# A change to a kernel

A Trainium2 kernel in raw Bass. Each change is traced through the code before it is run; then its result is given, and at the end why.

## The inputs

The reference program's inputs, by name, type and shape:

~~~text
x: float32 [128, 128, 512]
cond_2048: float32 [128, 1024]
L0_cond_ln_g: float32 [512]
L0_cond_ln_b: float32 [512]
L0_cond_ada_w: float32 [1536, 1024]
L0_cond_ada_b: float32 [1536]
L0_cond_in_proj_w: float32 [2048, 512]
L0_cond_conv_w: float32 [1024, 4]
L0_cond_conv_b: float32 [1024]
L0_cond_x_proj_w: float32 [96, 1024]
L0_cond_dt_proj_w: float32 [1024, 64]
L0_cond_dt_proj_b: float32 [1024]
L0_cond_A_log: float32 [1024, 16]
L0_cond_D_param: float32 [1024]
L0_cond_out_proj_w: float32 [512, 1024]
~~~

## The kernel

This version passes the check below.

~~~python
from contextlib import ExitStack
import concourse.bass as bass
from concourse import mybir
P = 128
F32 = mybir.dt.float32
ALU = mybir.AluOpType
ACT = mybir.ActivationFunctionType
EPS = 1e-5
SEQS = 4
NSLOT = 8
NBC = 4
EXP_TABLES = "natural_log_exp_and_others"
def mamba_program(nc, x, cond_t, ln_g, ln_b, ada_wt, ada_b, gate_b, in_proj_wt, conv_w, conv_b, x_proj_wt,
                  dt_proj_wt, dt_proj_b, a_log, d_param, out_proj_wt, out):
    NSEQ, T, D = x.shape
    DI = conv_w.shape[0]
    N = a_log.shape[1]
    R = dt_proj_wt.shape[0]
    DC = conv_w.shape[1]
    COND = cond_t.shape[0]
    E3 = ada_wt.shape[1]
    TOK = SEQS * T
    GROUPS = NSEQ // SEQS
    KD, K, KC = D // P, DI // P, COND // P
    KH = K // 2
    STEPS = 2 * N
    PAIRS = 2 * STEPS
    UNITS = 2 * PAIRS
    XR = R + 2 * N
    assert T == P and TOK == 512 and D == 512 and K == 8 and N == 16 and XR < P and GROUPS % 2 == 0
    Z_AHEAD = 4
    PRODUCTS = {"z": KD, "conv": KD, "out": K, "xdbl": K, "dt": 1, "turn": 1}
    PLAN = {h: [] for h in range(PAIRS)}
    FILLS, END = [], {}
    def lay(fills, begin, end):
        products = [(f, j) for f in fills for j in range(PRODUCTS[f[0]])]
        for n, (f, j) in enumerate(products):
            h = begin + n * (end - begin) // len(products)
            if PLAN[h] and PLAN[h][-1][0] == f:
                PLAN[h][-1] = (f, PLAN[h][-1][1], j + 1)
            else:
                PLAN[h].append((f, j, j + 1))
            END[f] = h
        FILLS.extend(fills)
    lay([("z", 4), ("dt", 4), ("z", 5), ("dt", 5), ("z", 6), ("dt", 6), ("z", 7), ("dt", 7)], 0, 10)
    lay([("out", b) for b in range(SEQS)], 10, 24)
    AT_TURN = 24
    lay([("turn", k) for k in range(KD)], 24, 27)
    lay([("conv", e) for e in range(KH)], 27, 37)
    lay([("z", 0), ("conv", 4), ("conv", 5), ("z", 1), ("conv", 6), ("conv", 7)], 37, 50)
    lay([("z", 2)], 50, 52)
    lay([("xdbl", 0)], 53, 56)
    lay([("dt", k) for k in range(KH)], 57, 57 + KH)
    lay([("z", 3)], 61, 63)
    SILU_U, SILU_Z = 53, END["z", K - 1] + 4
    def is_next(f):
        return f[0] in ("turn", "conv", "xdbl") or f == ("dt", f[1]) and f[1] < KH or f[0] == "z" and f[1] < Z_AHEAD
    FIRST = [f for f in FILLS if f[0] != "out"]
    SETUP = [("ada", j) for j in range(2 * KD)]
    SETUP += [("turn", k) for k in range(KD)] + [("conv", e) for e in range(K)]
    SETUP += [("z", 0), ("xdbl", 0), ("z", 1)] + [("dt", k) for k in range(KH)] + [("z", 2), ("z", 3), ("gate", 0)]
    LAST = [f for f in FILLS if not is_next(f)]
    TAIL = [("out", b) for b in range(SEQS)]
    def due(g, h, first, last, kind, lag, late_lag=None):
        for f in FILLS:
            if f[0] == kind:
                at = END[f] + (late_lag if late_lag is not None and is_next(f) else lag)
                if at == h and not (first and kind == "out") and not (last and is_next(f)):
                    yield g, f[1]
                if at == h + PAIRS and not first:
                    yield before(g), f[1]
    def before(g):
        i, p = g
        return (i, p - 1) if p else (i - 1, 1)
    def after(g):
        i, p = g
        return (i + 1, 0) if p else (i, 1)
    def upto(per_group, g, extra=0):
        i, p = g
        return i * (2 * per_group) + (per_group * p + extra)
    def fill_no(g, what):
        i, p = g
        nf = len(FILLS)
        if isinstance(i, int) and i == -1:
            n = SETUP.index(what)
        elif (isinstance(i, int) and 2 * i + p == 0):
            n = len(SETUP) + FIRST.index(what)
        elif isinstance(i, int) and 2 * i + p >= GROUPS - 1:
            n = len(SETUP) + len(FIRST) + nf * (GROUPS - 2)
            n += LAST.index(what) if 2 * i + p < GROUPS else len(LAST) + TAIL.index(what)
        else:
            at = len(SETUP) + len(FIRST) + nf * (p - 1) + FILLS.index(what)
            return at % 2, i * nf + at // 2, i * (2 * nf) + at
        return n % 2, n // 2, n
    def wait(eng, sem, value):
        if isinstance(value, int) and value <= 0:
            return
        eng.wait_ge(sem, value)
    with ExitStack() as ctx:
        def sb(name, shape):
            return ctx.enter_context(nc.sbuf_tensor(name, shape, F32))
        def ps(name, shape):
            return ctx.enter_context(nc.psum_tensor(name, shape, F32))
        def sem(name):
            return ctx.enter_context(nc.semaphore(name))
        w_in = sb("w_in", [P, KD, 2 * DI])
        w_out = sb("w_out", [P, K, D])
        w_x = sb("w_x", [P, K, XR])
        w_dt = sb("w_dt", [P, DI])
        ident = sb("ident", [P, P])
        a_neg = sb("a_neg", [P, K, N])
        d_skip = sb("d_skip", [P, K])
        conv_k = sb("conv_k", [P, K, DC])
        conv_c = sb("conv_c", [P, K])
        ln_gain = sb("ln_gain", [P, KD])
        ln_bias = sb("ln_bias", [P, KD])
        ada_bias = sb("ada_bias", [P, E3 // P])
        xn_scale = sb("xn_scale", [P, KD, NSEQ])
        xn_shift = sb("xn_shift", [P, KD, NSEQ])
        act_mem = sb("act_mem", [P, 3, K, TOK])
        u = [act_mem[:, 0], act_mem[:, 1]]
        z = act_mem[:, 2]
        xs = sb("xs", [P, SEQS, D])
        xnt = sb("xnt", [P, KD, TOK])
        xdbl = sb("xdbl", [P, TOK])
        dt = sb("dt", [P, K, TOK])
        v = sb("v", [P, K, TOK])
        hbuf = sb("hbuf", [P, NSLOT, TOK])
        bc = sb("bc", [P, NBC, 2, TOK])
        gate_bc = sb("gate_bc", [P, SEQS, D])
        x_res = sb("x_res", [P, SEQS, D])
        stats = sb("stats", [P, SEQS, 6])
        moments = sb("moments", [P, SEQS, 2])
        var_eps = sb("var_eps", [P, SEQS])
        rstd = sb("rstd", [P, SEQS])
        newton = sb("newton", [P, SEQS])
        w_ada = [m.rearrange("p k t -> p (k t)").rearrange("p (c e) -> p c e", c=KC) for m in (z, u[0], u[1])]
        cond_s = x_res[:, 2:4, :].rearrange("p k t -> p (k t)").rearrange("p (c b) -> p c b", c=KC)
        one_scale = v[:, 0, :].rearrange("p (k b) -> p k b", k=KD)
        gate_rows = x_res[:, 0]
        gate_bias = x_res[:, 1]
        y_acc = ps("y_acc", [P, KH, TOK])
        decay = ps("decay", [P, 2, TOK])
        bank = ps("bank", [P, 2, TOK])
        gate_dram = nc.dram_tensor("gate_rows_dram", (NSEQ, D), F32, kind="Internal").ap()
        bc_dram = nc.dram_tensor("bc_dram", (2, 2 * N, TOK), F32, kind="Internal").ap()
        s_small = sem("vectors_loaded")
        s_wada = [sem(f"ada_weights_{part}_loaded") for part in ("shift", "scale", "gate")]
        s_win = [sem(f"w_in_{part}_loaded") for part in ("x", "z")]
        s_wx = sem("w_x_and_w_dt_loaded")
        s_wout = sem("w_out_loaded")
        s_ident = sem("identity_made")
        s_set = sem("constants_set")
        s_cond = sem("cond_silu_made")
        s_ada = sem("ada_steps")
        s_gate_st = sem("gate_rows_stored")
        s_x = sem("x_loaded")
        s_ln = sem("norm_steps")
        s_rstd = sem("rstd_steps")
        s_filled = sem("bank_filled")
        s_free = [sem("bank0_free"), sem("bank1_free")]
        s_tap = sem("first_tap_made")
        s_conv = sem("conv_taps")
        s_u = sem("u_made")
        s_bcst = sem("bc_stored")
        s_bc = [sem(f"bc{j}_loaded") for j in range(NBC)]
        s_sp = sem("softplus_steps")
        s_dt = sem("dt_and_v_made")
        s_decay = sem("decays_made")
        s_drive = sem("drives_made")
        s_scan = sem("scans_done")
        s_hc = sem("hc_made")
        s_sum = sem("units_summed")
        s_y = sem("y_made")
        s_z = sem("silu_z_made")
        s_gated = sem("y_gated")
        s_res = sem("residual_loaded")
        s_oadd = sem("outputs_added")
        s_out = sem("out_stored")
        x_tok = x.rearrange("(g b) t d -> g t b d", b=SEQS)
        out_tok = out.rearrange("(g b) t d -> g t b d", b=SEQS)
        gate_g = gate_dram.rearrange("(g b) d -> g b d", b=SEQS)
        N_SMALL = 9
        ADA_STEPS = 4 * KD + 1
        NORM_STEPS = 3 * SEQS + 5
        def seq3(ap):
            return ap.rearrange("p (b t) -> p b t", b=SEQS)
        block = ctx.enter_context(nc.Block())
        def store_bc(sp, g):
            i, p = g
            b, used, n = fill_no(g, ("xdbl", 0))
            wait(sp, s_free[b], used + 1)
            sp.dma_start(bc_dram[1 - p], xdbl[R:XR, :]).then_inc(s_bcst, 16)
        def load_bc(sp, g, s):
            i, p = g
            n = s % N
            par = p if s < STEPS else 1 - p
            if s == STEPS:
                wait(sp, s_bcst, upto(16, g, 32))
            else:
                wait(sp, s_hc, upto(UNITS, g, 4 * (s - NBC) + 4))
            sp.dma_start(bc[:, s % NBC], bc_dram[par, n:2 * N:N].partition_broadcast(P)) \
                .then_inc(s_bc[s % NBC], 16)
        def load_residual(sp, g):
            i, p = g
            wait(sp, s_out, upto(16, g))
            sp.dma_start(x_res[:], x_tok[2 * i + p]).then_inc(s_res, 16)
            wait(sp, s_hc, upto(UNITS, g, 4 * (STEPS - NBC) + 4))
            sp.dma_start(gate_bc[:], gate_g[2 * i + p].partition_broadcast(P)).then_inc(s_res, 16)
        def store_out(sp, g):
            i, p = g
            wait(sp, s_oadd, upto(SEQS, g, SEQS))
            sp.dma_start(out_tok[2 * i + p], x_res[:]).then_inc(s_out, 16)
        def run_groups(eng, group):
            group((0, 0), True, False)
            group((0, 1), False, False)
            with eng.Fori(1, GROUPS // 2 - 1) as i:
                group((i, 0), False, False)
                group((i, 1), False, False)
            group((GROUPS // 2 - 1, 0), False, False)
            group((GROUPS // 2 - 1, 1), False, True)
        @block.sync
        def _(sp):
            sp.dma_start(xs[:], x_tok[0]).then_inc(s_x, 16)
            for dst, src in (
                (cond_s, cond_t.rearrange("(c p) b -> p c b", p=P)),
                (ada_bias[:], ada_b),
                (ln_gain[:], ln_g),
                (ln_bias[:], ln_b),
                (a_neg[:], a_log.rearrange("(k p) n -> p k n", p=P)),
                (conv_k[:], conv_w.rearrange("(k p) j -> p k j", p=P)),
                (conv_c[:], conv_b),
                (d_skip[:], d_param),
                (gate_bias, gate_b.partition_broadcast(P)),
            ):
                sp.dma_start(dst, src).then_inc(s_small, 16)
            ada_parts = ada_wt.rearrange("(c p) (q e) -> q p c e", p=P, q=3)
            in_parts = in_proj_wt.rearrange("(k p) (q e) -> q p k e", p=P, q=2)
            for q in range(2):
                sp.dma_start(w_ada[q], ada_parts[q]).then_inc(s_wada[q], 16)
            sp.dma_start(w_in[:, :, 0:DI], in_parts[0]).then_inc(s_win[0], 16)
            sp.dma_start(w_x[:], x_proj_wt.rearrange("(k p) e -> p k e", p=P)).then_inc(s_wx, 16)
            sp.wait_ge(s_set, 4)
            sp.dma_start(w_dt[0:R, :], dt_proj_wt).then_inc(s_wx, 16)
            sp.dma_start(w_dt[XR:XR + 1, :], dt_proj_b).then_inc(s_wx, 16)
            sp.dma_start(w_in[:, :, DI:], in_parts[1]).then_inc(s_win[1], 16)
            sp.dma_start(w_ada[2], ada_parts[2]).then_inc(s_wada[2], 16)
            sp.dma_start(w_out[:], out_proj_wt.rearrange("(k p) e -> p k e", p=P)).then_inc(s_wout, 16)
            store_bc(sp, (-1, 1))
            sp.wait_ge(s_bcst, 16)
            for s in range(NBC):
                load_bc(sp, (0, 0), s)
            sp.dma_start(xs[:], x_tok[1]).then_inc(s_x, 16)
            sp.wait_ge(s_ada, ADA_STEPS + 1)
            sp.dma_start(gate_dram, gate_rows).then_inc(s_gate_st, 16)
            sp.wait_ge(s_gate_st, 16)
            def group(g, first, last):
                i, p = g
                for s in range(STEPS):
                    if not first and s == 16:
                        store_out(sp, before(g))
                    if not last and s == 16 and (not isinstance(i, int) or 2 * i + p + 2 < GROUPS):
                        load_x(sp, g)
                    if not last and s == STEPS - NBC:
                        store_bc(sp, g)
                    if s == STEPS - NBC:
                        load_residual(sp, g)
                    if s < STEPS - NBC or not last:
                        load_bc(sp, g, s + NBC)
            def load_x(sp, g):
                i, p = g
                wait(sp, s_filled, fill_no(g, ("turn", KD - 1))[2] + 1)
                sp.dma_start(xs[:], x_tok[2 * i + p + 2]).then_inc(s_x, 16)
            run_groups(sp, group)
            store_out(sp, (GROUPS // 2 - 1, 1))
            sp.wait_ge(s_out, 16 * GROUPS)
        @block.tensor
        def _(pe):
            def take_bank(g, what):
                b, used, _ = fill_no(g, what)
                wait(pe, s_free[b], used)
                return bank[:, b]
            def wait_read(g, what):
                b, used, _ = fill_no(g, what)
                wait(pe, s_free[b], used + 1)
            def turn(g, k):
                o = take_bank(g, ("turn", k))
                if k == 0:
                    wait(pe, s_ln, upto(NORM_STEPS, after(g), NORM_STEPS))
                for b in range(SEQS):
                    mm = pe.transpose(o[:, b * T:(b + 1) * T], xs[:, b, k * P:(k + 1) * P], ident[:])
                mm.then_inc(s_filled, 1)
            def project(g, what, e, ks):
                if 0 in ks:
                    take_bank(g, what)
                if what == ("conv", 0) and 0 in ks:
                    wait_read(g, ("turn", KD - 2))
                    wait_read(g, ("turn", KD - 1))
                b, _, _ = fill_no(g, what)
                for k in ks:
                    mm = pe.matmul(bank[:, b], w_in[:, k, e * P:(e + 1) * P], xnt[:, k],
                                   start=(k == 0), stop=(k == KD - 1))
                if KD - 1 in ks:
                    mm.then_inc(s_filled, 1)
            def x_proj(g, ks):
                if 0 in ks:
                    take_bank(g, ("xdbl", 0))
                b, _, _ = fill_no(g, ("xdbl", 0))
                wait(pe, s_u, upto(2, after(g), 2 if ks[-1] >= KH else 1))
                for k in ks:
                    mm = pe.matmul(bank[0:XR, b], w_x[:, k], u[1 - g[1]][:, k], start=(k == 0), stop=(k == K - 1))
                if K - 1 in ks:
                    mm.then_inc(s_filled, 1)
            def dt_tile(g, k):
                o = take_bank(g, ("dt", k))
                if k == 0:
                    wait_read(g, ("xdbl", 0))
                pe.matmul(o, w_dt[:, k * P:(k + 1) * P], xdbl[:], start=True, stop=True).then_inc(s_filled, 1)
            def out_tile(g, b, ks):
                if 0 in ks:
                    take_bank(g, ("out", b))
                    if b == 0:
                        wait(pe, s_gated, upto(K, before(g), K))
                bk, _, _ = fill_no(g, ("out", b))
                for k in ks:
                    mm = pe.matmul(bank[:, bk], u[1 - g[1]][:, k, b * T:(b + 1) * T], w_out[:, k],
                                   start=(k == 0), stop=(k == K - 1))
                if K - 1 in ks:
                    mm.then_inc(s_filled, 1)
            def add_states(g, c):
                half, n, kb = c // (4 * N), c // 4 % N, c % 4
                if n == 0:
                    wait(pe, s_y, upto(K, g, KH * half - KH + kb + 1))
                wait(pe, s_hc, upto(UNITS, g, c + 1))
                pe.matmul(y_acc[:, kb], ident[:], hbuf[:, c % NSLOT], start=(n == 0), stop=(n == N - 1)) \
                    .then_inc(s_sum, 1)
            g = (-1, 1)
            pe.wait_ge(s_ident, 2)
            pe.wait_ge(s_cond, 2)
            for j in range(2 * KD):
                if j % KD == 0:
                    pe.wait_ge(s_wada[j // KD], 16)
                o = take_bank(g, ("ada", j))
                for c in range(KC):
                    mm = pe.matmul(o[:, 0:NSEQ], w_ada[j // KD][:, c, j % KD * P:(j % KD + 1) * P], cond_s[:, c],
                                   start=(c == 0), stop=(c == KC - 1))
                mm.then_inc(s_filled, 1)
            for k in range(KD):
                turn(g, k)
            pe.wait_ge(s_win[0], 16)
            for e in range(K):
                project(g, ("conv", e), e, range(KD))
            pe.wait_ge(s_win[1], 16)
            project(g, ("z", 0), K, range(KD))
            pe.wait_ge(s_wx, 16 * 3)
            x_proj(g, range(KH))
            x_proj(g, range(KH, K))
            project(g, ("z", 1), K + 1, range(KD))
            for k in range(KH):
                dt_tile(g, k)
            project(g, ("z", 2), K + 2, range(KD))
            project(g, ("z", 3), K + 3, range(KD))
            pe.wait_ge(s_wada[2], 16)
            o = take_bank(g, ("gate", 0))
            for c in range(KC):
                mm = pe.matmul(o, cond_s[:, c], w_ada[2][:, c], start=(c == 0), stop=(c == KC - 1))
            mm.then_inc(s_filled, 1)
            pe.wait_ge(s_wout, 16)
            def group(g, first, last):
                for h in range(PAIRS):
                    for (kind, t), begin, end in PLAN[h]:
                        if first and kind == "out" or last and is_next((kind, t)):
                            continue
                        if kind == "dt":
                            dt_tile(g, t)
                        elif kind == "z":
                            project(g, (kind, t), K + t, range(begin, end))
                        elif kind == "turn":
                            turn(g, t)
                        elif kind == "out":
                            out_tile(g, t, range(begin, end))
                        elif kind == "conv":
                            project(g, (kind, t), t, range(begin, end))
                        else:
                            x_proj(g, range(begin, end))
                    add_states(g, 2 * h)
                    add_states(g, 2 * h + 1)
            run_groups(pe, group)
            g = (GROUPS // 2, 0)
            for b in range(SEQS):
                out_tile(g, b, range(K))
        @block.scalar
        def _(act):
            def decay_tile(g, c):
                half, n = c // (4 * N), c // 4 % N
                k = half * KH + c % 4
                if n == 0:
                    wait(act, s_dt, upto(2 * K, g, 2 * k + 2))
                wait(act, s_scan, upto(UNITS, g, c - 1))
                nc.scalar.activation(seq3(decay[:, c % 2])[:, :, 1:T], seq3(dt[:, k])[:, :, 1:T], ACT.Exp,
                                     scale=a_neg[:, k, n:n + 1]).then_inc(s_decay, 1)
            def softplus(g, k, r):
                ga = g if k >= KH else after(g)
                b, used, n = fill_no(g, ("dt", k))
                if r == 0:
                    wait(act, s_filled, n + 1)
                    nc.scalar.activation(dt[:, k], bank[:, b], ACT.Abs).then_inc(s_sp, 1)
                if r == 1:
                    wait(act, s_sp, upto(3 * K, ga, 3 * k + 1))
                    nc.scalar.activation(dt[:, k], dt[:, k], ACT.Exp, scale=-1.0).then_inc(s_sp, 1)
                if r == 2:
                    wait(act, s_sp, upto(3 * K, ga, 3 * k + 2))
                    nc.scalar.activation(dt[:, k], dt[:, k], ACT.Ln, bias=1.0).then_inc(s_sp, 1)
            def first_root(g):
                ga = after(g)
                wait(act, s_ln, upto(NORM_STEPS, ga, 2 * SEQS + 1))
                nc.scalar.activation(rstd[:], var_eps[:], ACT.Ln).then_inc(s_rstd, 1)
                wait(act, s_rstd, upto(2, ga, 1))
                nc.scalar.activation(rstd[:], rstd[:], ACT.Exp, scale=-0.5).then_inc(s_rstd, 1)
            def copy_z(g, e):
                b, used, n = fill_no(g, ("z", e))
                wait(act, s_gated, upto(K, g, e + 1 if e < Z_AHEAD else e + 1 - K))
                wait(act, s_filled, n + 1)
                nc.scalar.activation(z[:, e], bank[:, b], ACT.Copy).then_inc(s_free[b], 1)
            def xn_tile(g, k):
                i, p = g
                b, used, n = fill_no(g, ("turn", k))
                wait(act, s_filled, n + 1)
                for j in range(SEQS):
                    col = i * (2 * SEQS) + ((p + 1) * SEQS + j)
                    a = nc.scalar.activation(xnt[:, k, j * T:(j + 1) * T], bank[:, b, j * T:(j + 1) * T],
                                             ACT.Identity, scale=xn_scale[:, k, bass.ds(col, 1)],
                                             bias=xn_shift[:, k, bass.ds(col, 1)])
                a.then_inc(s_free[b], 1)
            def first_tap(g, e):
                b, used, n = fill_no(g, ("conv", e))
                wait(act, s_filled, n + 1)
                nc.scalar.activation(u[1 - g[1]][:, e], bank[:, b], ACT.Identity, scale=conv_k[:, e, DC - 1:DC],
                                     bias=conv_c[:, e:e + 1]).then_inc(s_tap, 1)
            def silu_u(g, half):
                for e in (KH * half + KH - 2, KH * half + KH - 1):
                    b, used, n = fill_no(g, ("conv", e))
                    wait(act, s_free[b], used + 1)
                t = u[1 - g[1]][:, half * KH:half * KH + KH]
                nc.scalar.activation(t, t, ACT.Silu).then_inc(s_u, 1)
            def silu_z(g, half):
                if half == 0:
                    b, used, n = fill_no(g, ("z", K - 1))
                    wait(act, s_free[b], used + 1)
                t = z[:, half * KH:half * KH + KH]
                nc.scalar.activation(t, t, ACT.Silu).then_inc(s_z, 1)
            def copy_xdbl(g):
                b, used, n = fill_no(g, ("xdbl", 0))
                wait(act, s_bcst, upto(16, g, 16))
                wait(act, s_filled, n + 1)
                nc.scalar.activation(xdbl[0:XR, :], bank[0:XR, b], ACT.Copy).then_inc(s_free[b], 1)
            nc.scalar.preload_act_table_set(EXP_TABLES)
            g = (-1, 1)
            first_root(g)
            act.wait_ge(s_small, 16 * N_SMALL)
            nc.scalar.activation(a_neg[:], a_neg[:], ACT.Exp).then_inc(s_cond, 1)
            nc.scalar.activation(cond_s, cond_s, ACT.Silu).then_inc(s_cond, 1)
            act.wait_ge(s_ada, ADA_STEPS)
            for k in range(KD):
                xn_tile(g, k)
            for e in range(K):
                first_tap(g, e)
                if e == KH + 1:
                    silu_u(g, 0)
            copy_z(g, 0)
            silu_u(g, 1)
            nc.scalar.preload_act_table_set(EXP_TABLES)
            copy_xdbl(g)
            copy_z(g, 1)
            for k in range(KH):
                for r in range(3):
                    softplus(g, k, r)
            copy_z(g, 2)
            copy_z(g, 3)
            act.wait_ge(s_set, 6)
            def group(g, first, last):
                for h in range(PAIRS):
                    if h == SILU_U and not last:
                        silu_u(g, 0)
                        silu_u(g, 1)
                        nc.scalar.preload_act_table_set(EXP_TABLES)
                    if h == SILU_Z:
                        silu_z(g, 0)
                        silu_z(g, 1)
                        nc.scalar.preload_act_table_set(EXP_TABLES)
                    decay_tile(g, 2 * h)
                    for gd, k in due(g, h, first, last, "dt", 3, 2):
                        softplus(gd, k, 2)
                    for gd, k in due(g, h, first, last, "dt", 2, 1):
                        softplus(gd, k, 0)
                    for gd, e in due(g, h, first, last, "z", 2):
                        copy_z(gd, e)
                    if h == AT_TURN - 6 and not last:
                        first_root(g)
                    for gd, k in due(g, h, first, last, "turn", 2):
                        xn_tile(gd, k)
                    for gd, e in due(g, h, first, last, "conv", 2):
                        first_tap(gd, e)
                    for gd, _ in due(g, h, first, last, "xdbl", 1):
                        copy_xdbl(gd)
                    decay_tile(g, 2 * h + 1)
                    for gd, k in due(g, h, first, last, "dt", 2, 1):
                        softplus(gd, k, 1)
            run_groups(act, group)
        @block.vector
        def _(dve):
            def statistics(g, b):
                if b == 0:
                    wait(dve, s_x, upto(16, after(g), 16))
                dve.bn_stats(stats[:, b], xs[:, b]).then_inc(s_ln, 1)
            def statistics_made(g):
                wait(dve, s_ln, upto(NORM_STEPS, after(g), SEQS))
            def aggregate(g):
                for b in range(SEQS):
                    dve.bn_aggr(moments[:, b], stats[:, b]).then_inc(s_ln, 1)
                wait(dve, s_ln, upto(NORM_STEPS, after(g), 2 * SEQS))
                dve.tensor_scalar(var_eps[:], moments[:, :, 1], EPS, None, ALU.add).then_inc(s_ln, 1)
            def root(g):
                ga = after(g)
                at = 2 * SEQS + 1
                wait(dve, s_rstd, upto(2, ga, 2))
                dve.tensor_tensor(newton[:], rstd[:], rstd[:], ALU.mult).then_inc(s_ln, 1)
                wait(dve, s_ln, upto(NORM_STEPS, ga, at + 1))
                dve.tensor_tensor(newton[:], newton[:], var_eps[:], ALU.mult).then_inc(s_ln, 1)
                wait(dve, s_ln, upto(NORM_STEPS, ga, at + 2))
                dve.tensor_scalar(newton[:], newton[:], -0.5, 1.5, ALU.mult, ALU.add).then_inc(s_ln, 1)
                wait(dve, s_ln, upto(NORM_STEPS, ga, at + 3))
                dve.tensor_tensor(rstd[:], rstd[:], newton[:], ALU.mult).then_inc(s_ln, 1)
            def normalise(g, b):
                if b == 0:
                    wait(dve, s_ln, upto(NORM_STEPS, after(g), 2 * SEQS + 5))
                dve.tensor_scalar(xs[:, b], xs[:, b], moments[:, b, 0:1], rstd[:, b:b + 1],
                                  ALU.subtract, ALU.mult).then_inc(s_ln, 1)
            def tap(g, e, j):
                b, used, n = fill_no(g, ("conv", e))
                back = j + 1
                if j == 0:
                    wait(dve, s_tap, upto(K, after(g), e + 1))
                else:
                    wait(dve, s_conv, upto(2 * K, after(g), 2 * e + j))
                acc = seq3(u[1 - g[1]][:, e])[:, :, back:T]
                t = dve.scalar_tensor_tensor(acc, seq3(bank[:, b])[:, :, 0:T - back],
                                             conv_k[:, e, DC - 1 - back:DC - back], acc, ALU.mult, ALU.add)
                if back < DC - 1:
                    t.then_inc(s_conv, 1)
                else:
                    t.then_inc(s_free[b], 1)
            def finish_dt(g, k, r):
                ga = g if k >= KH else after(g)
                b, used, n = fill_no(g, ("dt", k))
                if r == 0:
                    wait(dve, s_sp, upto(3 * K, ga, 3 * k + 3))
                    dve.scalar_tensor_tensor(dt[:, k], bank[:, b], 0.0, dt[:, k], ALU.max, ALU.add) \
                        .then_inc(s_free[b], 1)
                else:
                    wait(dve, s_free[b], used + 1)
                    if k == 0:
                        wait(dve, s_u, upto(2, ga, 2))
                    dve.tensor_tensor(v[:, k], dt[:, k], u[ga[1]][:, k], ALU.mult).then_inc(s_dt, 2)
            def drive(g, h):
                if h == PAIRS:
                    g, h = after(g), 0
                s = h // 2
                half, n = s // N, s % N
                k = half * KH + 2 * (h % 2)
                if n == 0:
                    wait(dve, s_dt, upto(2 * K, g, 2 * (k + 2)))
                wait(dve, s_sum, upto(UNITS, g, 2 * h + 2 - NSLOT))
                if h % 2 == 0:
                    wait(dve, s_bc[s % NBC], upto(16 * (STEPS // NBC), g, 16 * (s // NBC + 1)))
                at = 2 * h % NSLOT
                dve.tensor_tensor(hbuf[:, at:at + 2], v[:, k:k + 2],
                                  bc[:, s % NBC, 0].unsqueeze(1).broadcast_to([P, 2, TOK]), ALU.mult) \
                    .then_inc(s_drive, 1)
            def scan(g, c):
                t = hbuf[:, c % NSLOT]
                if c % 2 == 0:
                    wait(dve, s_drive, upto(PAIRS, g, c // 2 + 1))
                wait(dve, s_decay, upto(UNITS, g, c + 1))
                dve.tensor_tensor_scan(t, decay[:, c % 2], t, 0.0, ALU.mult, ALU.add).then_inc(s_scan, 1)
            def take_y(g, half, kb):
                k = half * KH + kb
                wait(dve, s_sum, upto(UNITS, g, 4 * (half * N + N - 1) + kb + 1))
                dve.scalar_tensor_tensor(u[g[1]][:, k], u[g[1]][:, k], d_skip[:, k:k + 1], y_acc[:, kb],
                                         ALU.mult, ALU.add).then_inc(s_y, 1)
            def gate_out(g, b):
                bk, used, n = fill_no(g, ("out", b))
                if b == 0:
                    wait(dve, s_res, upto(32, before(g), 32))
                wait(dve, s_filled, n + 1)
                dve.tensor_tensor(gate_bc[:, b], bank[:, bk], gate_bc[:, b], ALU.mult).then_inc(s_free[bk], 1)
            dve.memset(w_dt[:], 0.0).then_inc(s_set, 1)
            dve.memset(xdbl[:], 0.0).then_inc(s_set, 1)
            dve.wait_ge(s_set, 2)
            dve.memset(xdbl[XR:XR + 1, :], 1.0).then_inc(s_set, 1)
            dve.memset(decay[:], 0.0).then_inc(s_set, 1)
            g = (-1, 1)
            for b in range(SEQS):
                statistics(g, b)
            statistics_made(g)
            aggregate(g)
            root(g)
            for b in range(SEQS):
                normalise(g, b)
            dve.wait_ge(s_cond, 1)
            dve.tensor_scalar(a_neg[:], a_neg[:], -1.0, None, ALU.mult).then_inc(s_set, 2)
            dve.wait_ge(s_small, 16 * N_SMALL)
            done = 0
            dve.tensor_scalar(ada_bias[:, KD:2 * KD], ada_bias[:, KD:2 * KD], 1.0, None, ALU.add).then_inc(s_ada, 1)
            done += 1
            dve.wait_ge(s_ada, done)
            for k in range(KD):
                b, used, n = fill_no(g, ("ada", k))
                dve.wait_ge(s_filled, n + 1)
                dve.tensor_scalar(xn_shift[:, k], bank[:, b, 0:NSEQ], ada_bias[:, k:k + 1], None, ALU.add).then_inc(s_ada, 1)
                done += 1
                dve.wait_ge(s_ada, done)
                dve.sem_inc(s_free[b], 1)
            for k in range(KD):
                b, used, n = fill_no(g, ("ada", KD + k))
                dve.wait_ge(s_filled, n + 1)
                dve.tensor_scalar(one_scale[:, k], bank[:, b, 0:NSEQ], ada_bias[:, KD + k:KD + k + 1], None,
                                  ALU.add).then_inc(s_ada, 1)
                done += 1
                dve.wait_ge(s_ada, done)
                dve.sem_inc(s_free[b], 1)
                dve.tensor_scalar(xn_scale[:, k], one_scale[:, k], ln_gain[:, k:k + 1], None, ALU.mult).then_inc(s_ada, 1)
                dve.scalar_tensor_tensor(xn_shift[:, k], one_scale[:, k], ln_bias[:, k:k + 1], xn_shift[:, k],
                                         ALU.mult, ALU.add).then_inc(s_ada, 1)
                done += 2
            assert done == ADA_STEPS
            for e in range(K):
                for j in range(3):
                    tap(g, e, j)
            for k in range(KH):
                finish_dt(g, k, 0)
                finish_dt(g, k, 1)
                if k == 1:
                    drive((0, 0), 0)
            b, used, n = fill_no(g, ("gate", 0))
            dve.wait_ge(s_filled, n + 1)
            dve.tensor_tensor(gate_rows, bank[:, b], gate_bias, ALU.add).then_inc(s_ada, 1)
            dve.wait_ge(s_ada, ADA_STEPS + 1)
            dve.sem_inc(s_free[b], 1)
            def group(g, first, last):
                for h in range(PAIRS):
                    scan(g, 2 * h)
                    for gd, k in due(g, h, first, last, "dt", 4, 3):
                        finish_dt(gd, k, 0)
                    for gd, k in due(g, h, first, last, "dt", -1000, 3):
                        finish_dt(gd, k, 1)
                    for gd, e in due(g, h, first, last, "conv", 2):
                        tap(gd, e, 0)
                    for gd, e in due(g, h, first, last, "conv", 3):
                        tap(gd, e, 2)
                    if h < PAIRS - 1 or not last:
                        drive(g, h + 1)
                    if h == AT_TURN - 7 and not last:
                        statistics_made(g)
                    scan(g, 2 * h + 1)
                    for gd, k in due(g, h, first, last, "dt", 4, 1000):
                        finish_dt(gd, k, 1)
                    for gd, b in due(g, h, first, last, "out", 2):
                        gate_out(gd, b)
                    for gd, e in due(g, h, first, last, "conv", 2):
                        tap(gd, e, 1)
                    if not last:
                        if AT_TURN - 12 <= h < AT_TURN - 12 + SEQS:
                            statistics(g, h - (AT_TURN - 12))
                        if h == AT_TURN - 7:
                            aggregate(g)
                        if h == AT_TURN - 5:
                            root(g)
                        if AT_TURN - 4 <= h < AT_TURN:
                            normalise(g, h - (AT_TURN - 4))
                    if h == 1 and not first:
                        for kb in range(KH):
                            take_y(before(g), 1, kb)
                    if h == 2 * N + 1:
                        for kb in range(KH):
                            take_y(g, 0, kb)
            run_groups(dve, group)
            g = (GROUPS // 2, 0)
            for kb in range(KH):
                take_y(before(g), 1, kb)
            for b in range(SEQS):
                gate_out(g, b)
        @block.gpsimd
        def _(pool):
            def weigh(g, c):
                s = c // 4
                wait(pool, s_scan, upto(UNITS, g, c + 1))
                if c % 4 == 0:
                    wait(pool, s_bc[s % NBC], upto(16 * (STEPS // NBC), g, 16 * (s // NBC + 1)))
                nc.gpsimd.tensor_tensor(hbuf[:, c % NSLOT], hbuf[:, c % NSLOT], bc[:, s % NBC, 1],
                                        ALU.mult).then_inc(s_hc, 1)
            def gate_y(g, k):
                wait(pool, s_y, upto(K, g, k + 1))
                wait(pool, s_z, upto(2, g, k // KH + 1))
                nc.gpsimd.tensor_tensor(u[g[1]][:, k], u[g[1]][:, k], z[:, k], ALU.mult).then_inc(s_gated, 1)
            def add_residual(g, b):
                bk, used, n = fill_no(g, ("out", b))
                wait(pool, s_free[bk], used + 1)
                nc.gpsimd.tensor_tensor(x_res[:, b], x_res[:, b], gate_bc[:, b], ALU.add).then_inc(s_oadd, 1)
            pool.memset(ident[:], 0.0).then_inc(s_ident, 1)
            pool.wait_ge(s_ident, 1)
            pool.affine_select(out=ident[:], in_=ident[:], compare_op=ALU.not_equal, fill=1.0, base=0,
                               pattern=[[-1, P]], channel_multiplier=1).then_inc(s_ident, 1)
            def group(g, first, last):
                for h in range(PAIRS):
                    weigh(g, 2 * h)
                    if 2 <= h < 2 + KH and not first:
                        gate_y(before(g), KH + h - 2)
                    if 2 * N + 4 <= h < 2 * N + 4 + KH:
                        gate_y(g, h - 2 * N - 4)
                    weigh(g, 2 * h + 1)
                    for gd, b in due(g, h, first, last, "out", 3):
                        add_residual(gd, b)
            run_groups(pool, group)
            g = (GROUPS // 2, 0)
            for k in range(KH, K):
                gate_y(before(g), k)
            for b in range(SEQS):
                add_residual(g, b)
def kernel(**inputs):
    import numpy as _np
    import concourse.bacc as _bacc
    from concourse.bass_utils import run_bass_kernel_spmd as _run
    w = {k.replace("L0_cond_", ""): _np.asarray(a) for k, a in inputs.items()}
    def by_channel(a):
        return a.reshape(-1, P).T
    laid = {
        "x": w["x"], "cond_t": w["cond_2048"].T, "ln_g": by_channel(w["ln_g"]), "ln_b": by_channel(w["ln_b"]),
        "ada_wt": w["ada_w"].T, "ada_b": by_channel(w["ada_b"]), "gate_b": w["ada_b"][-w["ln_g"].size:], "in_proj_wt": w["in_proj_w"].T,
        "conv_w": w["conv_w"], "conv_b": by_channel(w["conv_b"]), "x_proj_wt": w["x_proj_w"].T,
        "dt_proj_wt": w["dt_proj_w"].T, "dt_proj_b": w["dt_proj_b"].reshape(1, -1),
        "a_log": w["A_log"], "d_param": by_channel(w["D_param"]), "out_proj_wt": w["out_proj_w"].T,
    }
    nc = _bacc.Bacc("TRN2", target_bir_lowering=False, num_devices=1)
    arrays, args = {}, []
    for name, a in laid.items():
        a = _np.ascontiguousarray(a)
        arrays[f"in_{name}"] = a
        args.append(nc.dram_tensor(f"in_{name}", a.shape, mybir.dt.from_np(a.dtype), kind="ExternalInput").ap())
    args.append(nc.dram_tensor("out_0", w["x"].shape, F32, kind="ExternalOutput").ap())
    mamba_program(nc, *args)
    r = _run(nc, [arrays], core_ids=[0])
    return r.results[0]["out_0"]
~~~

## The check

Each version is built for the chip and then run in the instruction-level simulator with its race detector on. The run must end, and the outputs must be finite and agree with the reference within bounds. A version can fail by a data race, a semaphore race, a deadlock, NaN or inf, wrong values, a read of memory that it has not written, or a refusal by the build. The simulator fills memory that was never written with NaN and refuses most reads of bytes that still belong to an earlier tile.

## Change 1, to the kernel above

~~~diff
--- before.py
+++ after.py
@@ -29,9 +29,9 @@
     XR = R + 2 * N
     assert T == P and TOK == 512 and D == 512 and K == 8 and N == 16 and XR < P and GROUPS % 2 == 0
     Z_AHEAD = 4
-    PRODUCTS = {"z": KD, "conv": KD, "out": K, "xdbl": K, "dt": 1, "turn": 1}
+    PRODUCTS = {"z": KD, "z0": KD, "gate": KC, "conv": KD, "out": K, "xdbl": K, "dt": 1, "turn": 1}
     PLAN = {h: [] for h in range(PAIRS)}
-    FILLS, END = [], {}
+    END = {}
     def lay(fills, begin, end):
         products = [(f, j) for f in fills for j in range(PRODUCTS[f[0]])]
         for n, (f, j) in enumerate(products):
@@ -41,31 +41,37 @@
             else:
                 PLAN[h].append((f, j, j + 1))
             END[f] = h
-        FILLS.extend(fills)
-    lay([("z", 4), ("dt", 4), ("z", 5), ("dt", 5), ("z", 6), ("dt", 6), ("z", 7), ("dt", 7)], 0, 10)
-    lay([("out", b) for b in range(SEQS)], 10, 24)
+        return fills
+    FILLS = lay([("z", 4), ("dt", 4), ("z", 5), ("dt", 5), ("z", 6), ("dt", 6), ("z", 7), ("dt", 7)], 0, 10)
+    FIRST = FILLS + lay([("z0", 1), ("z0", 2), ("z0", 3), ("gate", 0)], 10, 24)
+    FILLS += lay([("out", b) for b in range(SEQS)], 10, 24)
     AT_TURN = 24
-    lay([("turn", k) for k in range(KD)], 24, 27)
-    lay([("conv", e) for e in range(KH)], 27, 37)
-    lay([("z", 0), ("conv", 4), ("conv", 5), ("z", 1), ("conv", 6), ("conv", 7)], 37, 50)
-    lay([("z", 2)], 50, 52)
-    lay([("xdbl", 0)], 53, 56)
-    lay([("dt", k) for k in range(KH)], 57, 57 + KH)
-    lay([("z", 3)], 61, 63)
+    NEXT = lay([("turn", k) for k in range(KD)], 24, 27)
+    NEXT += lay([("conv", e) for e in range(KH)], 27, 37)
+    NEXT += lay([("z", 0), ("conv", 4), ("conv", 5), ("z", 1), ("conv", 6), ("conv", 7)], 37, 50)
+    NEXT += lay([("z", 2)], 50, 52)
+    NEXT += lay([("xdbl", 0)], 53, 56)
+    NEXT += lay([("dt", k) for k in range(KH)], 57, 57 + KH)
+    NEXT += lay([("z", 3)], 61, 63)
+    LAST = list(FILLS)
+    FIRST += NEXT
+    FILLS += NEXT
     SILU_U, SILU_Z = 53, END["z", K - 1] + 4
     def is_next(f):
-        return f[0] in ("turn", "conv", "xdbl") or f == ("dt", f[1]) and f[1] < KH or f[0] == "z" and f[1] < Z_AHEAD
-    FIRST = [f for f in FILLS if f[0] != "out"]
+        return f in NEXT
+    def left_out(f, first, last):
+        if f[0] in ("z0", "gate"):
+            return not first
+        return first and f[0] == "out" or last and is_next(f)
     SETUP = [("ada", j) for j in range(2 * KD)]
     SETUP += [("turn", k) for k in range(KD)] + [("conv", e) for e in range(K)]
-    SETUP += [("z", 0), ("xdbl", 0), ("z", 1)] + [("dt", k) for k in range(KH)] + [("z", 2), ("z", 3), ("gate", 0)]
-    LAST = [f for f in FILLS if not is_next(f)]
+    SETUP += [("z", 0), ("xdbl", 0)] + [("dt", k) for k in range(KH)]
     TAIL = [("out", b) for b in range(SEQS)]
     def due(g, h, first, last, kind, lag, late_lag=None):
-        for f in FILLS:
+        for f in FIRST if first else FILLS:
             if f[0] == kind:
                 at = END[f] + (late_lag if late_lag is not None and is_next(f) else lag)
-                if at == h and not (first and kind == "out") and not (last and is_next(f)):
+                if at == h and not left_out(f, first, last):
                     yield g, f[1]
                 if at == h + PAIRS and not first:
                     yield before(g), f[1]
@@ -221,7 +227,6 @@
             group((GROUPS // 2 - 1, 1), False, True)
         @block.sync
         def _(sp):
-            sp.dma_start(xs[:], x_tok[0]).then_inc(s_x, 16)
             for dst, src in (
                 (cond_s, cond_t.rearrange("(c p) b -> p c b", p=P)),
                 (ada_bias[:], ada_b),
@@ -238,6 +243,8 @@
             in_parts = in_proj_wt.rearrange("(k p) (q e) -> q p k e", p=P, q=2)
             for q in range(2):
                 sp.dma_start(w_ada[q], ada_parts[q]).then_inc(s_wada[q], 16)
+                if q == 0:
+                    sp.dma_start(xs[:], x_tok[0]).then_inc(s_x, 16)
             sp.dma_start(w_in[:, :, 0:DI], in_parts[0]).then_inc(s_win[0], 16)
             sp.dma_start(w_x[:], x_proj_wt.rearrange("(k p) e -> p k e", p=P)).then_inc(s_wx, 16)
             sp.wait_ge(s_set, 4)
@@ -251,9 +258,6 @@
             for s in range(NBC):
                 load_bc(sp, (0, 0), s)
             sp.dma_start(xs[:], x_tok[1]).then_inc(s_x, 16)
-            sp.wait_ge(s_ada, ADA_STEPS + 1)
-            sp.dma_start(gate_dram, gate_rows).then_inc(s_gate_st, 16)
-            sp.wait_ge(s_gate_st, 16)
             def group(g, first, last):
                 i, p = g
                 for s in range(STEPS):
@@ -263,6 +267,12 @@
                         load_x(sp, g)
                     if not last and s == STEPS - NBC:
                         store_bc(sp, g)
+                    if first and s == STEPS // 2:
+                        b, used, _ = fill_no(g, ("gate", 0))
+                        wait(sp, s_free[b], used + 1)
+                        sp.dma_start(gate_dram, gate_rows).then_inc(s_gate_st, 16)
+                    if first and s == STEPS - NBC:
+                        sp.wait_ge(s_gate_st, 16)
                     if s == STEPS - NBC:
                         load_residual(sp, g)
                     if s < STEPS - NBC or not last:
@@ -293,11 +303,10 @@
             def project(g, what, e, ks):
                 if 0 in ks:
                     take_bank(g, what)
-                if what == ("conv", 0) and 0 in ks:
-                    wait_read(g, ("turn", KD - 2))
-                    wait_read(g, ("turn", KD - 1))
                 b, _, _ = fill_no(g, what)
                 for k in ks:
+                    if what == ("conv", 0):
+                        wait_read(g, ("turn", k))
                     mm = pe.matmul(bank[:, b], w_in[:, k, e * P:(e + 1) * P], xnt[:, k],
                                    start=(k == 0), stop=(k == KD - 1))
                 if KD - 1 in ks:
@@ -355,26 +364,28 @@
             pe.wait_ge(s_wx, 16 * 3)
             x_proj(g, range(KH))
             x_proj(g, range(KH, K))
-            project(g, ("z", 1), K + 1, range(KD))
             for k in range(KH):
                 dt_tile(g, k)
-            project(g, ("z", 2), K + 2, range(KD))
-            project(g, ("z", 3), K + 3, range(KD))
-            pe.wait_ge(s_wada[2], 16)
-            o = take_bank(g, ("gate", 0))
-            for c in range(KC):
-                mm = pe.matmul(o, cond_s[:, c], w_ada[2][:, c], start=(c == 0), stop=(c == KC - 1))
-            mm.then_inc(s_filled, 1)
-            pe.wait_ge(s_wout, 16)
+            def gate_product(g, cs):
+                b, _, _ = fill_no(g, ("gate", 0))
+                if 0 in cs:
+                    take_bank(g, ("gate", 0))
+                    pe.wait_ge(s_wada[2], 16)
+                for c in cs:
+                    mm = pe.matmul(bank[:, b], cond_s[:, c], w_ada[2][:, c], start=(c == 0), stop=(c == KC - 1))
+                if KC - 1 in cs:
+                    mm.then_inc(s_filled, 1)
             def group(g, first, last):
                 for h in range(PAIRS):
                     for (kind, t), begin, end in PLAN[h]:
-                        if first and kind == "out" or last and is_next((kind, t)):
+                        if left_out((kind, t), first, last):
                             continue
                         if kind == "dt":
                             dt_tile(g, t)
-                        elif kind == "z":
+                        elif kind in ("z", "z0"):
                             project(g, (kind, t), K + t, range(begin, end))
+                        elif kind == "gate":
+                            gate_product(g, range(begin, end))
                         elif kind == "turn":
                             turn(g, t)
                         elif kind == "out":
@@ -383,6 +394,8 @@
                             project(g, (kind, t), t, range(begin, end))
                         else:
                             x_proj(g, range(begin, end))
+                    if first and h == PAIRS - 1:
+                        pe.wait_ge(s_wout, 16)
                     add_states(g, 2 * h)
                     add_states(g, 2 * h + 1)
             run_groups(pe, group)
@@ -417,9 +430,9 @@
                 nc.scalar.activation(rstd[:], var_eps[:], ACT.Ln).then_inc(s_rstd, 1)
                 wait(act, s_rstd, upto(2, ga, 1))
                 nc.scalar.activation(rstd[:], rstd[:], ACT.Exp, scale=-0.5).then_inc(s_rstd, 1)
-            def copy_z(g, e):
-                b, used, n = fill_no(g, ("z", e))
-                wait(act, s_gated, upto(K, g, e + 1 if e < Z_AHEAD else e + 1 - K))
+            def copy_z(g, e, fill="z"):
+                b, used, n = fill_no(g, (fill, e))
+                wait(act, s_gated, upto(K, g, e + 1 if is_next((fill, e)) else e + 1 - K))
                 wait(act, s_filled, n + 1)
                 nc.scalar.activation(z[:, e], bank[:, b], ACT.Copy).then_inc(s_free[b], 1)
             def xn_tile(g, k):
@@ -443,9 +456,9 @@
                     wait(act, s_free[b], used + 1)
                 t = u[1 - g[1]][:, half * KH:half * KH + KH]
                 nc.scalar.activation(t, t, ACT.Silu).then_inc(s_u, 1)
-            def silu_z(g, half):
+            def silu_z(g, half, first):
                 if half == 0:
-                    b, used, n = fill_no(g, ("z", K - 1))
+                    b, used, n = fill_no(g, ("z0", 3) if first else ("z", K - 1))
                     wait(act, s_free[b], used + 1)
                 t = z[:, half * KH:half * KH + KH]
                 nc.scalar.activation(t, t, ACT.Silu).then_inc(s_z, 1)
@@ -471,12 +484,9 @@
             silu_u(g, 1)
             nc.scalar.preload_act_table_set(EXP_TABLES)
             copy_xdbl(g)
-            copy_z(g, 1)
             for k in range(KH):
                 for r in range(3):
                     softplus(g, k, r)
-            copy_z(g, 2)
-            copy_z(g, 3)
             act.wait_ge(s_set, 6)
             def group(g, first, last):
                 for h in range(PAIRS):
@@ -484,9 +494,9 @@
                         silu_u(g, 0)
                         silu_u(g, 1)
                         nc.scalar.preload_act_table_set(EXP_TABLES)
-                    if h == SILU_Z:
-                        silu_z(g, 0)
-                        silu_z(g, 1)
+                    if h == (END["z0", 3] + 3 if first else SILU_Z):
+                        silu_z(g, 0, first)
+                        silu_z(g, 1, first)
                         nc.scalar.preload_act_table_set(EXP_TABLES)
                     decay_tile(g, 2 * h)
                     for gd, k in due(g, h, first, last, "dt", 3, 2):
@@ -495,6 +505,8 @@
                         softplus(gd, k, 0)
                     for gd, e in due(g, h, first, last, "z", 2):
                         copy_z(gd, e)
+                    for gd, e in due(g, h, first, last, "z0", 2):
+                        copy_z(gd, e, "z0")
                     if h == AT_TURN - 6 and not last:
                         first_root(g)
                     for gd, k in due(g, h, first, last, "turn", 2):
@@ -642,11 +654,6 @@
                 finish_dt(g, k, 1)
                 if k == 1:
                     drive((0, 0), 0)
-            b, used, n = fill_no(g, ("gate", 0))
-            dve.wait_ge(s_filled, n + 1)
-            dve.tensor_tensor(gate_rows, bank[:, b], gate_bias, ALU.add).then_inc(s_ada, 1)
-            dve.wait_ge(s_ada, ADA_STEPS + 1)
-            dve.sem_inc(s_free[b], 1)
             def group(g, first, last):
                 for h in range(PAIRS):
                     scan(g, 2 * h)
@@ -667,6 +674,10 @@
                         finish_dt(gd, k, 1)
                     for gd, b in due(g, h, first, last, "out", 2):
                         gate_out(gd, b)
+                    for gd, _ in due(g, h, first, last, "gate", 2):
+                        b, used, n = fill_no(gd, ("gate", 0))
+                        wait(dve, s_filled, n + 1)
+                        dve.tensor_tensor(gate_rows, bank[:, b], gate_bias, ALU.add).then_inc(s_free[b], 1)
                     for gd, e in due(g, h, first, last, "conv", 2):
                         tap(gd, e, 1)
                     if not last:
~~~

### Trace

1. The diff, hunk by hunk.
   - `PRODUCTS` gains `z0` (4) and `gate` (KC). `lay` returns its list. `FIRST`, `LAST`, `NEXT`, `FILLS` are rebuilt.
   - `SETUP` loses z1, z2, z3 and gate; `due` walks `FIRST` in the first group; `left_out` is new.
   - SP: the `xs` load moves after `w_ada[0]`. The gate store moves to s=16 of group (0,0), its wait to s=28.
   - PE: conv 0 waits for turn k before product k; `gate_product` and z0 run in the first group; the `s_wout` wait moves to h=63.
   - ACT: `copy_z` takes a fill name, and `silu_z` is later in the first group. DVE: the gate add moves into the group.

2. Do the lists alias wrongly? `FIRST = FILLS + lay(...)` makes a new list, so the later `FILLS += ...` does not touch it. `LAST = list(FILLS)` is taken at 8+4 = 12 entries. NEXT has 4+4+6+1+1+4+1 = 21. So FILLS = 33, FIRST = 8+4+21 = 33, SETUP = 8+4+8+2+4 = 26. The start of group (0,1) in `fill_no` is 26+33+33·0 = 59, which is what was issued before it. The last group starts at 59+33·30, matching groups 1 to 30. In the loop `at % 2` does not depend on i, since 2·nf is even. Numbering is consistent.

3. Does the PE issue in list order? PLAN holds [0,10) for the first eight, [10,24) for z0/gate and then out, [24,..) for NEXT. In the first group out is dropped by `left_out`, leaving z0 1, 2, 3, gate; elsewhere z0 and gate are dropped. The setup issues ada, turn, conv, z 0, xdbl, dt 0..3, as SETUP lists. Each fill still has one increment of `s_free[b]`: z0 in `copy_z`, gate in the DVE add.

4. Hours. `w_ada` views hold 8·512 = 4096 elements, so KC = 8, and `cond_s` holds 1024, so NSEQ = 128 and GROUPS = 32. z0+gate make 20 products over 14 hours: END of z0 1, 2, 3 is 12, 14, 17; gate runs 18 to 23. z 7 and dt 7 end at 9.

5. Can a bank wait deadlock in the first group? z0 1 (index 8) at h=10 needs z 7 freed, which ACT does at h=11 after `decay_tile(22)`, needing `s_scan` 21. Drive 10 needs `s_sum` 14; the PE has given 20. z0 2 (index 9) starts at h=10+56//20=12 and needs dt 7 freed by DVE at h=13. Before that come drive 13, needing `s_sum` 2·13+2-8 = 20, and scan 26, needing decay 27, itself needing scan 25. The PE has given 24, and the softplus steps of dt 7 end at ACT h=12. z0 3 at h=15 needs z0 1, copied at 14. Gate at 18 needs z0 2, copied at 16.

6. Turn 1 (index 13) at h=24 needs gate (index 11), freed by DVE at h=25 after scan 51. The PE stands before unit 48, with `s_sum` 48. Drive 26 at h=25 needs 2·26+2-8 = 46. Decay 51 needs scan 50. Turn copies are due on ACT only at h=26, so ACT is not waiting on the PE there. Progress continues.

7. SP at s=16: it arrives after `load_bc` of 19, which waits `s_hc` 64, about h=31. The `load_x` wait is for turn 3, issued at h=26. The gate bank is free at h=25. bc tiles through s=19 were already requested, enough for h up to 39. Neither new wait blocks a load that gate needs.

8. Are the gate weights intact in `w_ada[2]`, that is u[1]? The first group reads and writes u[0] until `first_tap` writes `u[1 - g[1]]`. That ACT write waits `s_filled` for conv 0, a later PE matmul than the gate product. The skill's TensorE page says MATMULs complete in program order, so the count covers the gate read. The load into u[1] is covered by `pe.wait_ge(s_wada[2], 16)` before the product.

9. Are `cond_s`, `gate_rows` and `gate_bias` safe in `x_res`? The residual load overwrites all of it at s=28. SP first waits `s_free[b]` ≥ used+1 at s=16, which follows the DVE add, which follows the PE product through `s_filled`. Then `sp.wait_ge(s_gate_st, 16)` closes the store's read. The same wait precedes the load of `gate_bc` from `gate_dram`, so the DRAM read is after the write.

10. Is the gate add legal? One PSUM input, one SBUF input, float32 SBUF output, 128 by 512, on the vector engine. `gate_bias` was covered by the DVE wait of 16·9 on `s_small`. The removed `s_ada` target has no waiter left: ACT needs only ADA_STEPS = 17, still reached.

11. z0 products read `xnt` up to h=17. The next writes to `xnt` are `xn_tile` at h=26, behind turn's `s_filled`, issued after z0. Their columns use K+t with t = 1..3, and `copy_z` puts them in z[:, 1..3]. `is_next(("z0", e))` is false, so its gated wait is e+1-8 ≤ 0 and skipped; no earlier gate reads z. The old z bytes (`w_ada[0]`) were read by ada products long before.

12. `silu_z` in the first group is at h=20. z 7 was copied at 11, z0 3 at 19, z 0 in the setup. The wait names z0 3's bank; the other copies are earlier on ACT, which the skill's PSUM page calls strict FIFO, and the z0 3 copy completes after them. `gate_y` starts at h=36 and waits `s_z`. `EXP_TABLES` is reloaded before the next decay.

13. Conv 0: product k reads `xnt[:, k]` and waits turn k's free, which follows the last of its four activations. After k=3 all four are done, so conv 1 onward needs none. `take_bank` still waits for turn 2 in the same bank.

14. Removed waits. `s_wout` is now met at h=63 of (0,0); the first out tile is at h=10 of (0,1). The load of `x_tok[1]` into `xs` still follows `store_bc`, whose wait on xdbl's bank comes after all setup turns. The moved `xs` load is guarded by `s_x`. DVE goes straight to scan 0, whose drive was issued in the setup and whose count is waited on.

15. Carry-overs: z 3 ends at 62 and is copied at h=0 of the next group, with `before(g)` = (0,0) numbered through FIRST. z0 (last copy 19) and gate (25) never cross the border, so their absence from FILLS loses no consumer.

16. Weighing: no fault was found. The riskiest new access is the gate product reading u[1] and `cond_s` deep in the first group. It is closed by `first_tap`'s `wait(act, s_filled, n + 1)` and by SP's `wait(sp, s_free[b], used + 1)` ahead of the residual load. The tightest bank wait, turn 1 on gate, leaves `s_sum` at 48 against 46 needed. The forecast is a pass.

Verdict before the run: it passes the check (chance of passing: 92 in 100).

### Result

The version passed the check.

## Why change 1 passed

A near version deadlocked:

~~~text
DeadlockException: Deadlock detected!
simulate(): machine quiescent with 45 timeline(s) still parked — deadlock:
  core 0 I-12328: parked on SemWait { wait: SyncWait { sync_type: semaphore, id: 131, ant_name: Some("scans_done"), wait_mode: sem_ge_imm, wait_value: Some(30), wait_reg: None }, receive_overhead_ns: 35 }
  core 0 I-4240: parked on SemWait { wait: SyncWait { sync_type: semaphore, id: 136, ant_name: Some("y_gated"), wait_mode: sem_ge_imm, wait_value: Some(2), wait_reg: None }, receive_overhead_ns: 4 }
[cut]
~~~

From that version to this one:

~~~diff
--- before.py
+++ after.py
@@ -433,5 +433,5 @@
             def copy_z(g, e, fill="z"):
                 b, used, n = fill_no(g, (fill, e))
-                wait(act, s_gated, upto(K, g, e + 1 if e < Z_AHEAD else e + 1 - K))
+                wait(act, s_gated, upto(K, g, e + 1 if is_next((fill, e)) else e + 1 - K))
                 wait(act, s_filled, n + 1)
                 nc.scalar.activation(z[:, e], bank[:, b], ACT.Copy).then_inc(s_free[b], 1)
~~~

In group (0,0) z tiles 1 to 3 now arrive as `z0` fills. They are this group's own z, so nothing gated frees their bytes first. `copy_z` holds because its wait tests `is_next((fill, e))`. For `("z0", 1)` that is false, the value is 1+1-8 = -6, and `wait` skips it.

The near version tested `e < Z_AHEAD`, so the same copy asked `s_gated` for 1+1 = 2. That is the message's `y_gated` wait of 2. `y_gated` rises only in `gate_y`, which waits `s_z`. `s_z` rises in `silu_z`, issued at h=20 on the same ACT queue, behind the copy at h=14. That is a cycle.

The other printed wait fits. ACT stops after `decay_tile(28)`, scan 28 brings `scans_done` to 29, and `weigh(29)` on Pool asks for 30. The pairing of instruction ids with these lines is likely; the message gives only semaphores and values. The rule comes from the code: an in-order queue must not wait for an increment that depends on its own later instruction. For every fill named `z` both tests give the same value, so only `z0` differs.

The trace in hindsight. The forecast was right. Step 11 decided it: `is_next(("z0", e))` is false, so the gated wait is skipped. It treats this in a sentence, and the closing step ranks the gate product as the riskiest access instead, without following what a positive value would do on ACT. The counts of steps 4 to 6 recount correctly: ends 12, 14, 17 and 23, `s_sum` 48 given against 46 needed. The pass settles in the simulator the doubts about bank waits, the reuse of u[1] and `x_res`, and the late gate store; a chip run is not run.

To carry over. When a fill for the next group is given a variant that serves the current group, recompute every guard chosen by tile index, and check that no in-order queue waits for an increment that depends on its own later instruction.
